# A change to a kernel

A Trainium2 kernel in Tile for eight cores. Each change is traced through the code before it is run; then its result is given, and at the end why.

## The inputs

From the reference program:

~~~python
kernel_name = 'mk_flamingo_gated_d1_seqx_r4_92af99'
~~~

The reference program's inputs, by name, type and shape, before any split over the cores:

~~~text
x: bfloat16 [4, 512, 512]
ctx_2048: bfloat16 [4, 512, 512]
g_xattn: bfloat16 [1]
g_ffn: bfloat16 [1]
L0_xattn_Wq: bfloat16 [512, 512]
L0_xattn_bq: bfloat16 [512]
L0_xattn_Wk: bfloat16 [512, 512]
L0_xattn_bk: bfloat16 [512]
L0_xattn_Wv: bfloat16 [512, 512]
L0_xattn_bv: bfloat16 [512]
L0_xattn_Wo: bfloat16 [512, 512]
L0_xattn_bo: bfloat16 [512]
L0_ffn_weight: bfloat16 [512, 512]
L0_ffn_scale_weight: bfloat16 [512]
L0_ffn_bias: bfloat16 [512]
~~~

## The kernel

This version passes the check below.

~~~python
import concourse.bass as bass
import concourse.tile as tile
from concourse import mybir
from concourse.replica_groups import get_cc_xor_peer_info
BF = mybir.dt.bfloat16
F32 = mybir.dt.float32
ALU = mybir.AluOpType
ACTF = mybir.ActivationFunctionType
AX = mybir.AxisListType
GROUP = [list(range(8))]
ALL8 = ("core_a", "core_b", "hbm")
def input_shard_spec():
    return {
        "x": (("core_a", "core_b"), "hbm", None),
        "ctx_2048": (("core_a", "core_b"), "hbm", None),
        "L0_xattn_Wq": (ALL8, None),
        "L0_xattn_Wk": (ALL8, None),
        "L0_xattn_Wv": (ALL8, None),
        "L0_xattn_Wo": (ALL8, None),
        "L0_ffn_weight": (ALL8, None),
        "L0_ffn_scale_weight": (ALL8,),
    }
def kernel(tc, ins, outs):
    nc = tc.nc
    ET = mybir.EngineType
    out = outs[0]
    with (
        tc.sbuf_pool(name="const", bufs=1) as cst,
        tc.sbuf_pool(name="work", bufs=2) as wk,
        tc.psum_pool(name="ptr", bufs=2) as ptr,
        tc.psum_pool(name="pmm", bufs=4) as pmm,
        tc.psum_pool(name="pres", bufs=2) as pres,
    ):
        x_flat = ins["x"][:, :, :].flatten_outer_dims().rearrange("(t p) d -> p t d", p=128)
        c_flat = ins["ctx_2048"][:, :, :].flatten_outer_dims().rearrange("(t p) d -> p t d", p=128)
        ctx = cst.tile([128, 2, 512], BF, name="ctx")
        xs = cst.tile([128, 2, 512], BF, name="xs")
        wkeys = {"k": "L0_xattn_Wk", "q": "L0_xattn_Wq", "v": "L0_xattn_Wv", "o": "L0_xattn_Wo", "f": "L0_ffn_weight"}
        wn = {k: cst.tile([128, 256], BF, name="wn_" + k) for k in wkeys}
        gg = cst.tile([128, 2], BF, name="gg")
        scr = cst.tile([128, 1], BF, name="scr")
        bias = cst.tile([128, 512], BF, name="bias")
        bias2 = cst.tile([128, 512], BF, name="bias2")
        wT = {k: cst.tile([128, 8, 256], BF, name="wT_" + k) for k in wkeys}
        recv = [cst.tile([128, 8, w], BF, name="recv%d" % i) for i, w in enumerate((512, 256, 256))]
        shared = [wT[k][:] for k in wkeys] + [r[:] for r in recv]
        with tc.collective(replica_groups=GROUP, shared_outs=shared, sems=10) as cc, tc.manual_schedule():
            def load_w(k):
                nc.sync.dma_start(out=wn[k][:], in_=ins[wkeys[k]][:, :].rearrange("o (h f) -> h o f", h=2))
            load_w("k")
            load_w("q")
            nc.sync.dma_start(out=ctx[:], in_=c_flat)
            nc.sync.dma_start(out=xs[:], in_=x_flat)
            load_w("v")
            load_w("o")
            load_w("f")
            nc.sync.dma_start(out=scr[:], in_=ins["L0_ffn_scale_weight"][:].unsqueeze(0).unsqueeze(2)
                              .broadcast_to([2, 64, 1]))
            ident = cst.tile([128, 128], BF, name="ident")
            mL = cst.tile([128, 4, 2, 16], BF, name="mL")
            mR = cst.tile([128, 16, 2, 16], BF, name="mR")
            epsv = cst.tile([128, 1], F32, name="epsv")
            negid = cst.tile([128, 128], BF, name="negid")
            blk1 = cst.tile([128, 128], BF, name="blk1")
            nc.vector.memset(ident[:], 0.0)
            nc.vector.memset(mR[:], 0.0)
            nc.vector.memset(bias[:], 0.0)
            nc.vector.memset(mL[:], 0.0)
            nc.vector.memset(epsv[:], 1e-5)
            nc.vector.memset(blk1[:], 0.0)
            for r in range(4):
                nc.vector.memset(blk1[32 * r:32 * r + 32, 32 * r:32 * r + 32], 1.0)
            nc.gpsimd.affine_select(out=ident[:], in_=ident[:], compare_op=ALU.not_equal, fill=1.0,
                                    base=0, pattern=[[-1, 128]], channel_multiplier=1)
            nc.vector.memset(bias2[:], 0.0)
            for i, k in enumerate("kqv"):
                nc.gpsimd.dma_start(out=bias[i:i + 1, :], in_=ins["L0_xattn_b" + k][:].unsqueeze(0))
            nc.sync.dma_start(out=bias2[0:1, :], in_=ins["L0_xattn_bo"][:].unsqueeze(0))
            nc.sync.dma_start(out=bias2[1:2, :], in_=ins["L0_ffn_bias"][:].unsqueeze(0))
            nc.vector.tensor_scalar(negid[:], ident[:], -1.0, None, op0=ALU.mult)
            tg = cst.tile([128, 2], F32, name="tg")
            gsel = cst.tile([128, 2], BF, name="gsel")
            scf = cst.tile([128, 1], F32, name="scf")
            def evac(eng, o, i):
                if eng == "a":
                    nc.scalar.copy(o, i)
                else:
                    nc.vector.tensor_copy(o, i)
            incs = []
            def share(k, sem, src, eng, paired):
                ps = ptr.tile([128, 4, 64], BF, name="tr", tag="tr")
                for c in range(2):
                    nc.tensor.transpose(ps[:, 2 * c:2 * c + 2, :].rearrange("p h o -> p (h o)"),
                                        src[:, c * 128:(c + 1) * 128], ident[:])
                ws = cst.tile([128, 4, 64], BF, name="ws_" + k)
                if paired:
                    evac(eng, ws[:].rearrange("p c (d e) -> p c d e", e=2), ps[:].rearrange("p c (e d) -> p c d e", e=2))
                else:
                    evac(eng, ws[:], ps[:])
                n = cc.remote_dma_broadcast_einops(wT[k][:], ws[:].rearrange("p c o -> p (c o)"),
                                                   remote_sem=sem, repeat="R p f -> S p R f")
                incs.append((sem, n, k))
            def wap(k, c):
                return wT[k][:].rearrange("p r (c o) -> p r c o", c=4)[:, :, (c % 2) * 2 + c // 2, :]
            def transpose_act(src, eng, name):
                dst = wk.tile([128, 4, 128], BF, name=name, tag=name)
                ps = ptr.tile([128, 4, 128], BF, name="tr", tag="tr")
                for c in range(4):
                    nc.tensor.transpose(ps[:, c, :], src[:, c * 128:(c + 1) * 128], ident[:])
                evac(eng, dst[:], ps[:])
                return dst
            def stats(src):
                st = wk.tile([128, 6], F32, name="st", tag="st")
                nc.vector.bn_stats(st[:], src)
                return moments(st[:])
            def moments(st):
                mv = wk.tile([128, 2], F32, name="mv", tag="mv")
                lv = wk.tile([128, 1], F32, name="lv", tag="lv")
                rs = wk.tile([128, 1], F32, name="rs", tag="rs")
                nc.vector.bn_aggr(mv[:], st)
                nc.scalar.activation(lv[:], mv[:, 1:2], ACTF.Ln, bias=epsv[:])
                nc.scalar.activation(rs[:], lv[:], ACTF.Exp, scale=-0.5)
                return mv, rs
            def project(actT, k, bi, name, eng="a"):
                ps = pmm.tile([128, 512], F32, name="mm", tag="mm")
                mms = [lambda c=c: nc.tensor.matmul(ps[:], actT[:, c, :], wap(k, c), start=c == 0, stop=False,
                                                    skip_group_check=True) for c in range(4)]
                mms.append(lambda: nc.tensor.matmul(
                    ps[:], ident[:, bi:bi + 1].broadcast_to([128, 128]),
                    bias[:].rearrange("p (a e d) -> p a d e", e=2, d=32), start=False, stop=True,
                    skip_group_check=True))
                def copy_out():
                    nat = wk.tile([128, 512], BF, name=name, tag=name)
                    evac(eng, nat[:], ps[:])
                    return nat
                return mms, copy_out
            def run(mms):
                for f in mms:
                    f()
            def to_heads(nat, name):
                o = wk.tile([128, 32, 16], BF, name=name, tag=name)
                nc.vector.transpose(o[:].rearrange("p t h -> p (t h)").bitcast(F32).rearrange("p (t a) -> p a t", a=8),
                                    nat[:].bitcast(F32).rearrange("p (a d) -> p a d", d=32))
                return o
            def v_pairs(vt):
                v2 = wk.tile([128, 16, 32], BF, name="v2", tag="v2")
                nc.vector.transpose(v2[:], vt[:].rearrange("p (a t) h -> p a (t h)", t=2))
                return v2
            def mask():
                s = pmm.tile([128, 16, 32], F32, name="mm", tag="mm")
                nc.tensor.matmul(s[:].rearrange("p a c -> p (a c)"), mL[:].rearrange("p r t h -> p (r t h)"),
                                 mR[:].rearrange("p a t g -> p (a t g)"), start=True, stop=True, skip_group_check=True)
                return s
            def quads(body):
                for p in range(16):
                    for r in range(4):
                        body(p, slice(32 * r, 32 * r + 32))
            def scores(s, qT, kT):
                q = qT[:].rearrange("p t h -> p (t h)")
                k = kT[:].rearrange("p t h -> p (t h)")
                quads(lambda p, rr: nc.tensor.matmul(s[rr, p, :], q[rr, 32 * p:32 * p + 32], k[rr, 32 * p:32 * p + 32],
                                                     start=False, stop=True, skip_group_check=True))
            def rowmax(s):
                mx = wk.tile([128, 16], BF, name="mx", tag="mx")
                nc.vector.tensor_reduce(mx[:], s[:], axis=AX.X, op=ALU.max)
                return mx
            def expo(s, mx):
                nc.tensor.matmul(s[:], negid[:], mx[:].unsqueeze(2).broadcast_to([128, 16, 32]), start=False,
                                 stop=True, skip_group_check=True)
                pr = wk.tile([128, 8, 32, 2], BF, name="pr", tag="pr")
                nc.scalar.activation(pr[:].rearrange("p a c e -> p a e c"),
                                     s[:].rearrange("p (a e) c -> p a e c", e=2), ACTF.Exp)
                return pr
            def p_transpose(pr):
                pT = wk.tile([128, 8, 32, 2], BF, name="pT", tag="pT")
                nc.vector.transpose(pT[:].rearrange("p a c e -> p (a c e)").bitcast(F32),
                                    pr[:].rearrange("p a c e -> p (a c e)").bitcast(F32))
                return pT
            def log_sums(pT):
                sm = pmm.tile([128, 512], F32, name="mm", tag="mm")
                nc.tensor.matmul(sm[:], blk1[:], pT[:].rearrange("p a c e -> p (a c e)"), start=True, stop=True)
                ls = wk.tile([128, 512], F32, name="ls", tag="ls")
                nc.scalar.activation(ls[:], sm[:], ACTF.Ln)
                return ls
            def inv(ls):
                rc = wk.tile([128, 8, 2, 32], F32, name="rc", tag="rc")
                nc.scalar.activation(rc[:].rearrange("p a e c -> p a c e"),
                                     ls[:].rearrange("p (a c e) -> p a c e", a=8, e=2), ACTF.Exp, scale=-1.0)
                return rc
            def pv_mm(vP, pT):
                pv = pmm.tile([128, 512], F32, name="mm", tag="mm")
                quads(lambda p, rr: nc.tensor.matmul(pv[rr, 32 * p:32 * p + 32], vP[rr, p, :], pT[rr, p // 2, :, p % 2],
                                                     start=True, stop=True, skip_group_check=True))
                return pv
            def attn_nat(pv, rc):
                o = wk.tile([128, 8, 32, 2], BF, name="o", tag="o")
                nc.vector.tensor_mul(o[:].rearrange("p a t e -> p t a e"),
                                     pv[:].rearrange("p (t a e) -> p t a e", a=8, e=2),
                                     rc[:].rearrange("p x y c -> p (x y c)").rearrange("p (t a e) -> p t a e", a=8, e=2))
                an = wk.tile([128, 512], BF, name="an", tag="an")
                nc.vector.transpose(an[:].bitcast(F32), o[:].rearrange("p a t e -> p (a t e)").bitcast(F32))
                return an
            res = [pres.tile([128, 512], F32, name="res", tag="res") for _ in range(2)]
            def warm(n):
                for _ in range(n):
                    nc.tensor.matmul(res[1][:], ident[:], mR[:].rearrange("p a t g -> p (a t g)"),
                                     start=True, stop=True, skip_group_check=True)
            nc.scalar.preload_act_table_set("natural_log_exp_and_others")
            warm(1)
            share("k", cc.sems[0], wn["k"], "v", True)
            share("q", cc.sems[1], wn["q"], "a", True)
            nc.gpsimd.dma_start(out=gg[:, 0:1], in_=ins["g_xattn"][:].unsqueeze(0).broadcast_to([128, 1]))
            nc.gpsimd.dma_start(out=gg[:, 1:2], in_=ins["g_ffn"][:].unsqueeze(0).broadcast_to([128, 1]))
            warm(2)
            cT = [transpose_act(ctx[:, t, :], "va"[t], "cT") for t in range(2)]
            share("v", cc.sems[2], wn["v"], "a", True)
            nc.gpsimd.affine_select(out=mL[:], in_=mL[:], compare_op=ALU.not_equal, fill=1.0,
                                    base=0, pattern=[[0, 4], [-1, 2], [0, 16]], channel_multiplier=1)
            nc.gpsimd.affine_select(out=mR[:], in_=mR[:], compare_op=ALU.not_equal, fill=-1e30,
                                    base=-1, pattern=[[0, 16], [1, 2], [0, 16]], channel_multiplier=1)
            xn = []
            st = [stats(xs[:, t, :]) for t in range(2)]
            for t in range(2):
                mv, rs = st[t]
                n = wk.tile([128, 512], BF, name="xn", tag="xn")
                nc.vector.tensor_scalar(n[:], xs[:, t, :], mv[:, 0:1], rs[:], op0=ALU.subtract, op1=ALU.mult)
                xn.append(n)
            def skip(ps, t, lo, hi):
                nc.tensor.matmul(ps, ident[:], xs[:, t, lo:hi], start=True, stop=False, skip_group_check=True)
            skip(res[0][:], 0, 0, 512)
            skip(res[1][:, 0:256], 1, 0, 256)
            for i, k in enumerate("kqv"):
                cc.wait_inc(incs[i][0], incs[i][1], acquire=[wT[k][:]])
            mk0, ck0 = project(cT[0], "k", 0, "kn")
            run(mk0)
            kn0 = ck0()
            xT0 = transpose_act(xn[0], "a", "xT")
            xT1 = transpose_act(xn[1], "v", "xT")
            mq0, cq0 = project(xT0, "q", 1, "qn")
            run(mq0)
            kT0 = to_heads(kn0, "kT")
            qn0 = cq0()
            mv0, cv0 = project(cT[0], "v", 2, "vn")
            run(mv0)
            qT0 = to_heads(qn0, "qT")
            s0 = mask()
            scores(s0, qT0, kT0)
            vn0 = cv0()
            mk1, ck1 = project(cT[1], "k", 0, "kn")
            run(mk1[:3])
            mx0 = rowmax(s0)
            pr0 = expo(s0, mx0)
            run(mk1[3:])
            vt0 = to_heads(vn0, "vt")
            vP0 = v_pairs(vt0)
            kn1 = ck1()
            mq1, cq1 = project(xT1, "q", 1, "qn")
            run(mq1[:3])
            pT0 = p_transpose(pr0)
            ls0 = log_sums(pT0)
            pv0 = pv_mm(vP0, pT0)
            run(mq1[3:])
            gm = cst.tile([128, 2], F32, name="gm")
            nc.vector.tensor_scalar(gm[:], gg[:], 40.0, None, op0=ALU.min)
            nc.scalar.activation(gm[:], gm[:], ACTF.Exp, scale=2.0)
            kT1 = to_heads(kn1, "kT")
            nc.vector.tensor_scalar(gm[:], gm[:], 1.0, None, op0=ALU.add)
            nc.vector.reciprocal(gm[:], gm[:])
            nc.vector.tensor_scalar(tg[:], gm[:], -2.0, 1.0, op0=ALU.mult, op1=ALU.add)
            rc0 = inv(ls0)
            qn1 = cq1()
            nc.vector.tensor_mul(scf[:], scr[:], tg[:, 1:2])
            nc.vector.tensor_mul(gsel[:], ident[:, 0:2], tg[:])
            wos = cst.tile([128, 256], BF, name="wos")
            wfs = cst.tile([128, 256], BF, name="wfs")
            nc.vector.tensor_scalar(wos[:].rearrange("p (a d e) -> p a d e", d=32, e=2),
                                    wn["o"][:].rearrange("p (a e d) -> p a d e", d=32, e=2), tg[:, 0:1], None,
                                    op0=ALU.mult)
            nc.vector.tensor_scalar(wfs[:], wn["f"][:], scf[:], None, op0=ALU.mult)
            share("o", cc.sems[3], wos, "v", False)
            share("f", cc.sems[3], wfs, "v", False)
            cc.wait_inc(cc.sems[3], incs[3][1] + incs[4][1], acquire=[wT["o"][:], wT["f"][:]])
            an0 = attn_nat(pv0, rc0)
            qT1 = to_heads(qn1, "qT")
            mv1, cv1 = project(cT[1], "v", 2, "vn")
            run(mv1)
            s1 = mask()
            scores(s1, qT1, kT1)
            aT0 = transpose_act(an0, "a", "aT")
            vn1 = cv1()
            mx1 = rowmax(s1)
            pr1 = expo(s1, mx1)
            vt1 = to_heads(vn1, "vt")
            pT1 = p_transpose(pr1)
            vP1 = v_pairs(vt1)
            def add_rows(ps, lo, hi, actT, k):
                i = "of".index(k)
                nc.tensor.matmul(ps, gsel[:, i:i + 1].broadcast_to([128, 128]), bias2[:, lo:hi],
                                 start=False, stop=False, skip_group_check=True)
                for c in range(4):
                    nc.tensor.matmul(ps, actT[:, c, :], wap(k, c)[:, lo // 64:hi // 64, :],
                                     start=False, stop=c == 3, skip_group_check=True)
            add_rows(res[0][:], 0, 512, aT0, "o")
            ls1 = log_sums(pT1)
            pv1 = pv_mm(vP1, pT1)
            def ln2(parts):
                st = wk.tile([128, len(parts), 6], F32, name="st2", tag="st2")
                for i, (ps, lo, hi) in enumerate(parts):
                    nc.vector.bn_stats(st[:, i, :], ps)
                mv, rs = moments(st[:])
                def normalise():
                    xn2 = wk.tile([128, 512], BF, name="xn2", tag="xn2")
                    for ps, lo, hi in parts:
                        nc.vector.tensor_scalar(xn2[:, lo:hi], ps, mv[:, 0:1], rs[:], op0=ALU.subtract, op1=ALU.mult)
                    return xn2
                return normalise
            norm0 = ln2([(res[0][:], 0, 512)])
            rc1 = inv(ls1)
            x20 = norm0()
            an1 = attn_nat(pv1, rc1)
            x2T0 = transpose_act(x20, "a", "x2T")
            aT1 = transpose_act(an1, "a", "aT")
            add_rows(res[0][:], 0, 512, x2T0, "f")
            nc.scalar.copy(recv[0][:, 0, :], res[0][:])
            resb = pmm.tile([128, 512], F32, name="mm", tag="mm")
            skip(resb[:, 0:256], 1, 256, 512)
            parts = [(res[1][:, 0:256], 0, 256), (resb[:, 0:256], 256, 512)]
            for ps, lo, hi in parts:
                add_rows(ps, lo, hi, aT1, "o")
            ov = out[:, :, :].flatten_outer_dims().rearrange("(r t p) f -> t p r f", r=8, t=2)
            def send(t, buf, cols, near, far):
                for arm in tc.SwitchCoreId([ET.Pool, ET.SP]):
                    rank = arm.logical % 8
                    if rank:
                        peer = get_cc_xor_peer_info(arm.logical, rank, node_id_4=arm.node_id_4)
                        cc.remote_dma(buf[:, rank, :], buf[:, 0, :], remote_sem=near if rank < 4 else far,
                                      pid=peer.peer_pid, routing_id=peer.peer_routing_id,
                                      dma_engine_mask=peer.peer_dma_mask)
                    else:
                        for sem, lo, hi in ((near, 1, 4), (far, 4, 8)):
                            total = 0
                            for r in range(lo, hi):
                                peer = get_cc_xor_peer_info(arm.logical + r, r, node_id_4=arm.node_id_4)
                                total += bin(peer.peer_dma_mask).count("1")
                            cc.wait_inc(sem, total, acquire=[buf[:, lo:hi, :]])
                        for lo, hi in ((0, 4), (4, 8)):
                            nc.sync.dma_start(out=ov[t][:, lo:hi, slice(*cols)], in_=buf[:, lo:hi, :])
            send(0, recv[0], (0, 512), cc.sems[4], cc.sems[5])
            x21 = ln2(parts)()
            x2T1 = transpose_act(x21, "a", "x2T")
            add_rows(*parts[0], x2T1, "f")
            nc.scalar.copy(recv[1][:, 0, :], parts[0][0])
            add_rows(*parts[1], x2T1, "f")
            nc.vector.tensor_copy(recv[2][:, 0, :], parts[1][0])
            send(1, recv[1], (0, 256), cc.sems[6], cc.sems[7])
            send(1, recv[2], (256, 512), cc.sems[8], cc.sems[9])
~~~

## The check

Each version is built for the chip and then run in the instruction-level simulator with its race detector on. The run must end, and the outputs must be finite and agree with the reference within bounds. A version can fail by a data race, a semaphore race, a deadlock, NaN or inf, wrong values, a read of memory that it has not written, or a refusal by the build. The simulator fills memory that was never written with NaN and refuses most reads of bytes that still belong to an earlier tile. Tile gives a tile its slot at its first write; tiles of one tag take their slots in the order in which the code first writes them, while other ready work may be reordered; a deadlock over slots is found when the kernel is built. The race detector takes semaphore waits and drains, with what follows from them, as order. Queue order serves between TensorE's matmuls and transposes, except in the row-tile case below; on another engine it does not order a compute instruction's write after an earlier compute instruction's read, whatever the distance. It also counts as data races, when nothing orders them, two engines on one PSUM bank and 32-partition quadrant, reads included; two matmuls from different row tiles of one tiling mode into one bank and quadrant; and two Pool instructions in which different Q7 cores both read or both write the same 16 partitions, the cores being counted from each operand's start partition. A wait on an engine's compute instruction covers its earlier compute instructions. Most reads of SBUF or PSUM bytes last written under another tensor's name are refused, padding included.

## Change 1, to the kernel above

~~~diff
--- before.py
+++ after.py
@@ -39,12 +39,12 @@
         wn = {k: cst.tile([128, 256], BF, name="wn_" + k) for k in wkeys}
         gg = cst.tile([128, 2], BF, name="gg")
         scr = cst.tile([128, 1], BF, name="scr")
-        bias = cst.tile([128, 512], BF, name="bias")
+        bias = [cst.tile([128, 512], BF, name="bias%d" % i) for i in range(3)]
         bias2 = cst.tile([128, 512], BF, name="bias2")
         wT = {k: cst.tile([128, 8, 256], BF, name="wT_" + k) for k in wkeys}
         recv = [cst.tile([128, 8, w], BF, name="recv%d" % i) for i, w in enumerate((512, 256, 256))]
         shared = [wT[k][:] for k in wkeys] + [r[:] for r in recv]
-        with tc.collective(replica_groups=GROUP, shared_outs=shared, sems=10) as cc, tc.manual_schedule():
+        with tc.collective(replica_groups=GROUP, shared_outs=shared, sems=11) as cc, tc.manual_schedule():
             def load_w(k):
                 nc.sync.dma_start(out=wn[k][:], in_=ins[wkeys[k]][:, :].rearrange("o (h f) -> h o f", h=2))
             load_w("k")
@@ -64,7 +64,8 @@
             blk1 = cst.tile([128, 128], BF, name="blk1")
             nc.vector.memset(ident[:], 0.0)
             nc.vector.memset(mR[:], 0.0)
-            nc.vector.memset(bias[:], 0.0)
+            for b in bias:
+                nc.vector.memset(b[:], 0.0)
             nc.vector.memset(mL[:], 0.0)
             nc.vector.memset(epsv[:], 1e-5)
             nc.vector.memset(blk1[:], 0.0)
@@ -74,10 +75,14 @@
                                     base=0, pattern=[[-1, 128]], channel_multiplier=1)
             nc.vector.memset(bias2[:], 0.0)
             for i, k in enumerate("kqv"):
-                nc.gpsimd.dma_start(out=bias[i:i + 1, :], in_=ins["L0_xattn_b" + k][:].unsqueeze(0))
+                nc.gpsimd.dma_start(out=bias[i][0:1, :], in_=ins["L0_xattn_b" + k][:].unsqueeze(0))
             nc.sync.dma_start(out=bias2[0:1, :], in_=ins["L0_xattn_bo"][:].unsqueeze(0))
             nc.sync.dma_start(out=bias2[1:2, :], in_=ins["L0_ffn_bias"][:].unsqueeze(0))
             nc.vector.tensor_scalar(negid[:], ident[:], -1.0, None, op0=ALU.mult)
+            halves = cst.tile([128, 128], F32, name="halves")
+            for h in range(2):
+                nc.vector.tensor_add(halves[:, 64 * h:64 * h + 64], ident[:, 0:64], ident[:, 64:128])
+            nc.vector.tensor_scalar(halves[:], halves[:], 0.5, None, op0=ALU.mult)
             tg = cst.tile([128, 2], F32, name="tg")
             gsel = cst.tile([128, 2], BF, name="gsel")
             scf = cst.tile([128, 1], F32, name="scf")
@@ -109,26 +114,32 @@
                     nc.tensor.transpose(ps[:, c, :], src[:, c * 128:(c + 1) * 128], ident[:])
                 evac(eng, dst[:], ps[:])
                 return dst
+            mvs = []
             def stats(src):
                 st = wk.tile([128, 6], F32, name="st", tag="st")
                 nc.vector.bn_stats(st[:], src)
                 return moments(st[:])
             def moments(st):
-                mv = wk.tile([128, 2], F32, name="mv", tag="mv")
+                mv = cst.tile([128, 2], F32, name="mv%d" % len(mvs))
+                mvs.append(mv)
                 lv = wk.tile([128, 1], F32, name="lv", tag="lv")
                 rs = wk.tile([128, 1], F32, name="rs", tag="rs")
                 nc.vector.bn_aggr(mv[:], st)
                 nc.scalar.activation(lv[:], mv[:, 1:2], ACTF.Ln, bias=epsv[:])
                 nc.scalar.activation(rs[:], lv[:], ACTF.Exp, scale=-0.5)
                 return mv, rs
-            def project(actT, k, bi, name, eng="a"):
+            def project(actT, k, bi, name, eng="a", early=False):
                 ps = pmm.tile([128, 512], F32, name="mm", tag="mm")
-                mms = [lambda c=c: nc.tensor.matmul(ps[:], actT[:, c, :], wap(k, c), start=c == 0, stop=False,
-                                                    skip_group_check=True) for c in range(4)]
-                mms.append(lambda: nc.tensor.matmul(
-                    ps[:], ident[:, bi:bi + 1].broadcast_to([128, 128]),
-                    bias[:].rearrange("p (a e d) -> p a d e", e=2, d=32), start=False, stop=True,
-                    skip_group_check=True))
+                mms = [lambda c=c: nc.tensor.matmul(ps[:], actT()[:, c, :], wap(k, c), start=c == 0 and not early,
+                                                    stop=c == 3 and early, skip_group_check=True) for c in range(4)]
+                def add_bias():
+                    nc.tensor.matmul(ps[:], ident[:, 0:1].broadcast_to([128, 128]),
+                                     bias[bi][:].rearrange("p (a e d) -> p a d e", e=2, d=32), start=early,
+                                     stop=not early, skip_group_check=True)
+                if early:
+                    add_bias()
+                else:
+                    mms.append(add_bias)
                 def copy_out():
                     nat = wk.tile([128, 512], BF, name=name, tag=name)
                     evac(eng, nat[:], ps[:])
@@ -213,120 +224,145 @@
             nc.gpsimd.dma_start(out=gg[:, 1:2], in_=ins["g_ffn"][:].unsqueeze(0).broadcast_to([128, 1]))
             warm(2)
             cT = [transpose_act(ctx[:, t, :], "va"[t], "cT") for t in range(2)]
+            mv0, rs0 = stats(xs[:, 0, :])
             share("v", cc.sems[2], wn["v"], "a", True)
             nc.gpsimd.affine_select(out=mL[:], in_=mL[:], compare_op=ALU.not_equal, fill=1.0,
                                     base=0, pattern=[[0, 4], [-1, 2], [0, 16]], channel_multiplier=1)
             nc.gpsimd.affine_select(out=mR[:], in_=mR[:], compare_op=ALU.not_equal, fill=-1e30,
                                     base=-1, pattern=[[0, 16], [1, 2], [0, 16]], channel_multiplier=1)
-            xn = []
-            st = [stats(xs[:, t, :]) for t in range(2)]
-            for t in range(2):
-                mv, rs = st[t]
+            def normalise(t, mv, rs):
                 n = wk.tile([128, 512], BF, name="xn", tag="xn")
                 nc.vector.tensor_scalar(n[:], xs[:, t, :], mv[:, 0:1], rs[:], op0=ALU.subtract, op1=ALU.mult)
-                xn.append(n)
+                return n
             def skip(ps, t, lo, hi):
                 nc.tensor.matmul(ps, ident[:], xs[:, t, lo:hi], start=True, stop=False, skip_group_check=True)
+            xT = []
+            mk0, ck0 = project(lambda: cT[0], "k", 0, "kn", early=True)
+            mk1, ck1 = project(lambda: cT[1], "k", 0, "kn", early=True)
+            mq0, cq0 = project(lambda: xT[0], "q", 1, "qn", early=True)
+            mq1, cq1 = project(lambda: xT[1], "q", 1, "qn", early=True)
             skip(res[0][:], 0, 0, 512)
             skip(res[1][:, 0:256], 1, 0, 256)
             for i, k in enumerate("kqv"):
                 cc.wait_inc(incs[i][0], incs[i][1], acquire=[wT[k][:]])
-            mk0, ck0 = project(cT[0], "k", 0, "kn")
             run(mk0)
+            mv1, rs1 = stats(xs[:, 1, :])
             kn0 = ck0()
-            xT0 = transpose_act(xn[0], "a", "xT")
-            xT1 = transpose_act(xn[1], "v", "xT")
-            mq0, cq0 = project(xT0, "q", 1, "qn")
+            xn0 = normalise(0, mv0, rs0)
+            xT.append(transpose_act(xn0, "v", "xT"))
+            xn1 = normalise(1, mv1, rs1)
             run(mq0)
+            qn0 = cq0()
             kT0 = to_heads(kn0, "kT")
-            qn0 = cq0()
-            mv0, cv0 = project(cT[0], "v", 2, "vn")
-            run(mv0)
+            gm = cst.tile([128, 2], F32, name="gm")
+            nc.vector.tensor_scalar(gm[:], gg[:], 40.0, None, op0=ALU.min)
+            nc.scalar.activation(gm[:], gm[:], ACTF.Exp, scale=2.0)
+            xT.append(transpose_act(xn1, "a", "xT"))
+            mvv0, cv0 = project(lambda: cT[0], "v", 2, "vn")
+            run(mvv0)
+            s0 = mask()
             qT0 = to_heads(qn0, "qT")
-            s0 = mask()
+            nc.vector.tensor_scalar(gm[:], gm[:], 1.0, None, op0=ALU.add)
+            nc.vector.reciprocal(gm[:], gm[:])
+            nc.vector.tensor_scalar(tg[:], gm[:], -2.0, 1.0, op0=ALU.mult, op1=ALU.add)
+            nc.vector.tensor_mul(scf[:], scr[:], tg[:, 1:2])
+            nc.vector.tensor_mul(gsel[:], ident[:, 0:2], tg[:])
             scores(s0, qT0, kT0)
             vn0 = cv0()
-            mk1, ck1 = project(cT[1], "k", 0, "kn")
-            run(mk1[:3])
+            run(mk1)
+            kn1 = ck1()
+            wos = cst.tile([128, 256], BF, name="wos")
+            nc.vector.tensor_scalar(wos[:].rearrange("p (a d e) -> p a d e", d=32, e=2),
+                                    wn["o"][:].rearrange("p (a e d) -> p a d e", d=32, e=2), tg[:, 0:1], None,
+                                    op0=ALU.mult)
+            wf6 = cst.tile([128, 6], F32, name="wf6")
+            wfm = cst.tile([128, 2], F32, name="wfm")
+            wfs = cst.tile([128, 256], BF, name="wfs")
+            vt0 = to_heads(vn0, "vt")
             mx0 = rowmax(s0)
             pr0 = expo(s0, mx0)
-            run(mk1[3:])
-            vt0 = to_heads(vn0, "vt")
             vP0 = v_pairs(vt0)
-            kn1 = ck1()
-            mq1, cq1 = project(xT1, "q", 1, "qn")
-            run(mq1[:3])
+            run(mq1)
             pT0 = p_transpose(pr0)
             ls0 = log_sums(pT0)
             pv0 = pv_mm(vP0, pT0)
-            run(mq1[3:])
-            gm = cst.tile([128, 2], F32, name="gm")
-            nc.vector.tensor_scalar(gm[:], gg[:], 40.0, None, op0=ALU.min)
-            nc.scalar.activation(gm[:], gm[:], ACTF.Exp, scale=2.0)
-            kT1 = to_heads(kn1, "kT")
-            nc.vector.tensor_scalar(gm[:], gm[:], 1.0, None, op0=ALU.add)
-            nc.vector.reciprocal(gm[:], gm[:])
-            nc.vector.tensor_scalar(tg[:], gm[:], -2.0, 1.0, op0=ALU.mult, op1=ALU.add)
             rc0 = inv(ls0)
             qn1 = cq1()
-            nc.vector.tensor_mul(scf[:], scr[:], tg[:, 1:2])
-            nc.vector.tensor_mul(gsel[:], ident[:, 0:2], tg[:])
-            wos = cst.tile([128, 256], BF, name="wos")
-            wfs = cst.tile([128, 256], BF, name="wfs")
-            nc.vector.tensor_scalar(wos[:].rearrange("p (a d e) -> p a d e", d=32, e=2),
-                                    wn["o"][:].rearrange("p (a e d) -> p a d e", d=32, e=2), tg[:, 0:1], None,
-                                    op0=ALU.mult)
-            nc.vector.tensor_scalar(wfs[:], wn["f"][:], scf[:], None, op0=ALU.mult)
-            share("o", cc.sems[3], wos, "v", False)
-            share("f", cc.sems[3], wfs, "v", False)
-            cc.wait_inc(cc.sems[3], incs[3][1] + incs[4][1], acquire=[wT["o"][:], wT["f"][:]])
-            an0 = attn_nat(pv0, rc0)
+            kT1 = to_heads(kn1, "kT")
+            nc.vector.bn_stats(wf6[:], wn["f"][:])
+            nc.vector.bn_aggr(wfm[:], wf6[:])
+            share("o", cc.sems[3], wos, "a", False)
             qT1 = to_heads(qn1, "qT")
-            mv1, cv1 = project(cT[1], "v", 2, "vn")
-            run(mv1)
             s1 = mask()
             scores(s1, qT1, kT1)
+            mps = ptr.tile([128, 512], F32, name="tr", tag="tr")
+            nc.tensor.matmul(mps[:, 0:1], halves[:], wfm[:, 0:1], start=True, stop=True)
+            an0 = attn_nat(pv0, rc0)
+            mvv1, cv1 = project(lambda: cT[1], "v", 2, "vn")
+            run(mvv1)
+            nc.vector.tensor_copy(wfm[:, 1:2], mps[:, 0:1])
+            nc.vector.tensor_scalar(wfs[:], wn["f"][:], wfm[:, 1:2], scf[:], op0=ALU.subtract, op1=ALU.mult)
             aT0 = transpose_act(an0, "a", "aT")
+            share("f", cc.sems[4], wfs, "v", False)
+            for i, k in ((3, "o"), (4, "f")):
+                cc.wait_inc(incs[i][0], incs[i][1], acquire=[wT[k][:]])
+            mx1 = rowmax(s1)
             vn1 = cv1()
-            mx1 = rowmax(s1)
             pr1 = expo(s1, mx1)
             vt1 = to_heads(vn1, "vt")
+            def add_bias2(ps, lo, hi, i, stop):
+                nc.tensor.matmul(ps, gsel[:, i:i + 1].broadcast_to([128, 128]), bias2[:, lo:hi],
+                                 start=False, stop=stop, skip_group_check=True)
+            def add_o(ps, lo, hi, aT):
+                add_bias2(ps, lo, hi, 0, False)
+                for c in range(4):
+                    nc.tensor.matmul(ps, aT[:, c, :], wap("o", c)[:, lo // 64:hi // 64, :],
+                                     start=False, stop=c == 3, skip_group_check=True)
+            add_o(res[0][:], 0, 512, aT0)
+            vP1 = v_pairs(vt1)
             pT1 = p_transpose(pr1)
-            vP1 = v_pairs(vt1)
-            def add_rows(ps, lo, hi, actT, k):
-                i = "of".index(k)
-                nc.tensor.matmul(ps, gsel[:, i:i + 1].broadcast_to([128, 128]), bias2[:, lo:hi],
-                                 start=False, stop=False, skip_group_check=True)
-                for c in range(4):
-                    nc.tensor.matmul(ps, actT[:, c, :], wap(k, c)[:, lo // 64:hi // 64, :],
-                                     start=False, stop=c == 3, skip_group_check=True)
-            add_rows(res[0][:], 0, 512, aT0, "o")
             ls1 = log_sums(pT1)
             pv1 = pv_mm(vP1, pT1)
-            def ln2(parts):
+            def shifted(t, parts, mv, name):
+                nm = wk.tile([128, 1], F32, name="nm", tag="nm")
+                nc.gpsimd.tensor_scalar(nm[:], mv[:, 0:1], -1.0, 1.0, op0=ALU.mult, op1=ALU.mult)
+                rb = wk.tile([128, 512], BF, name="rb", tag="rb")
+                for ps, lo, hi in parts:
+                    nc.scalar.activation(rb[:, lo:hi], ps, ACTF.Identity, bias=nm[:])
+                return rb
+            def moments2(parts):
                 st = wk.tile([128, len(parts), 6], F32, name="st2", tag="st2")
                 for i, (ps, lo, hi) in enumerate(parts):
                     nc.vector.bn_stats(st[:, i, :], ps)
-                mv, rs = moments(st[:])
-                def normalise():
-                    xn2 = wk.tile([128, 512], BF, name="xn2", tag="xn2")
-                    for ps, lo, hi in parts:
-                        nc.vector.tensor_scalar(xn2[:, lo:hi], ps, mv[:, 0:1], rs[:], op0=ALU.subtract, op1=ALU.mult)
-                    return xn2
-                return normalise
-            norm0 = ln2([(res[0][:], 0, 512)])
+                return moments(st[:])[1]
+            def residual(parts):
+                rf = wk.tile([128, 512], F32, name="rf", tag="rf")
+                for ps, lo, hi in parts:
+                    add_bias2(ps, lo, hi, 1, True)
+                for ps, lo, hi in parts:
+                    nc.scalar.copy(rf[:, lo:hi], ps)
+                return rf
+            def ffn(ps, lo, hi, rT):
+                for c in range(4):
+                    nc.tensor.matmul(ps, rT[:, c, :], wap("f", c)[:, lo // 64:hi // 64, :],
+                                     start=c == 0, stop=c == 3, skip_group_check=True)
+            part0 = [(res[0][:], 0, 512)]
+            rb0 = shifted(0, part0, mv0, "rb")
+            rsd0 = moments2(part0)
             rc1 = inv(ls1)
-            x20 = norm0()
+            r2T0 = transpose_act(rb0, "a", "rT")
+            rf0 = residual(part0)
             an1 = attn_nat(pv1, rc1)
-            x2T0 = transpose_act(x20, "a", "x2T")
+            f0 = pmm.tile([128, 512], F32, name="mm", tag="mm")
+            ffn(f0[:], 0, 512, r2T0)
             aT1 = transpose_act(an1, "a", "aT")
-            add_rows(res[0][:], 0, 512, x2T0, "f")
-            nc.scalar.copy(recv[0][:, 0, :], res[0][:])
+            nc.vector.scalar_tensor_tensor(out=recv[0][:, 0, :], in0=f0[:], scalar=rsd0[:], in1=rf0[:],
+                                           op0=ALU.mult, op1=ALU.add)
             resb = pmm.tile([128, 512], F32, name="mm", tag="mm")
             skip(resb[:, 0:256], 1, 256, 512)
             parts = [(res[1][:, 0:256], 0, 256), (resb[:, 0:256], 256, 512)]
             for ps, lo, hi in parts:
-                add_rows(ps, lo, hi, aT1, "o")
+                add_o(ps, lo, hi, aT1)
             ov = out[:, :, :].flatten_outer_dims().rearrange("(r t p) f -> t p r f", r=8, t=2)
             def send(t, buf, cols, near, far):
                 for arm in tc.SwitchCoreId([ET.Pool, ET.SP]):
@@ -345,12 +381,15 @@
                             cc.wait_inc(sem, total, acquire=[buf[:, lo:hi, :]])
                         for lo, hi in ((0, 4), (4, 8)):
                             nc.sync.dma_start(out=ov[t][:, lo:hi, slice(*cols)], in_=buf[:, lo:hi, :])
-            send(0, recv[0], (0, 512), cc.sems[4], cc.sems[5])
-            x21 = ln2(parts)()
-            x2T1 = transpose_act(x21, "a", "x2T")
-            add_rows(*parts[0], x2T1, "f")
-            nc.scalar.copy(recv[1][:, 0, :], parts[0][0])
-            add_rows(*parts[1], x2T1, "f")
-            nc.vector.tensor_copy(recv[2][:, 0, :], parts[1][0])
-            send(1, recv[1], (0, 256), cc.sems[6], cc.sems[7])
-            send(1, recv[2], (256, 512), cc.sems[8], cc.sems[9])
+            rb1 = shifted(1, parts, mv1, "rb")
+            rsd1 = moments2(parts)
+            r2T1 = transpose_act(rb1, "a", "rT")
+            rf1 = residual(parts)
+            fs = [pmm.tile([128, 512], F32, name="mm", tag="mm") for _ in range(2)]
+            for i, (ps, lo, hi) in enumerate(parts):
+                ffn(fs[i][:, 0:256], lo, hi, r2T1)
+                nc.vector.scalar_tensor_tensor(out=recv[1 + i][:, 0, :], in0=fs[i][:, 0:256], scalar=rsd1[:],
+                                               in1=rf1[:, lo:hi], op0=ALU.mult, op1=ALU.add)
+            send(0, recv[0], (0, 512), cc.sems[5], cc.sems[6])
+            send(1, recv[1], (0, 256), cc.sems[7], cc.sems[8])
+            send(1, recv[2], (256, 512), cc.sems[9], cc.sems[10])
~~~

### Trace

1. The diff in order.
   - `bias` becomes three tiles. `sems` goes from 10 to 11. The memsets and bias DMAs follow, each DMA into row 0 of its own tile.
   - `halves` [128,128] F32 is new, built on DVE.
   - `moments` puts `mv` in `cst` under names `mv0`..`mv3`.
   - `project` takes a lambda and gains `early` (bias first with `start=True`).
   - The middle is reordered: four early projections, gate arithmetic moved up, `wf6`/`wfm`/`mps` new, "o" and "f" on sems 3 and 4.
   - `ln2` and `add_rows` give way to `shifted`, `moments2`, `residual` and `ffn` (tags nm, rb, rf, rT).
   - All three sends now stand at the end, on sems 5 to 10.

2. PSUM space. `ptr` 2 + `pmm` 4 + `pres` 2 is 8 banks. `mps` [128,512] F32 is 2048 bytes per partition, one bank, so tag "tr" still fits its padded slots. SBUF growth is a few KiB.

3. Do the early projections starve tag "mm"? The first writes are mk0, mk1, mq0, mq1, which fill all four slots. The fifth is `mvv0` and the sixth `s0`. Before them the code emits `kn0 = ck0()` and `qn0 = cq0()`, the last readers of mk0 and mq0. `s0` must not need mk1's slot, since `run(mk1)` stands after `scores(s0, ...)` on the tensor queue. Slots come from a free pool, so the fifth and sixth take those of mk0 and mq0. Seventh and eighth are `sm` and `pv0`: by then `vn0`, `kn1` and `pr0` have released three, and only mq1 is live. Then `s1` and `mvv1` follow `ls0`, `qn1` and `an0`. The next pair is `sm` and `pv1`: `vn1` and `pr1` have released theirs. `f0` and `resb` come after `an1`; the two of `fs` come with only `resb` live. No cycle.

4. Tag "tr", two slots. Around the new tile the order is `share("o")`, `mps`, `aT0`, `share("f")`. `aT0` takes the slot of "o", released by its ScalarE copy. `share("f")` takes that of `mps`, released by `tensor_copy(wfm[:, 1:2], mps[:, 0:1])`. That copy needs only the matmul, issued earlier, whose inputs are DVE results emitted before it. DVE reaches the copy after `an0`, which needs `pv0` and `rc0`, both earlier. The queues advance.

5. Are early accumulations damaged? `add_bias` has `start=early`, then the four matmuls use `start=c == 0 and not early`, that is False. The Trainium skill's PSUM page says a first matmul clears written bits over its bank and quadrants and later ones accumulate. Each projection has its own bank, no other group starts in it in between, and the bias covers all 512 columns. The sum is the same five terms.

6. Bias content. `ident[:, 0:1]` broadcast selects row 0 of `bias[bi]`; rows 1 to 127 are memset to zero. `bi` 0, 1, 2 match k, q, v. Lambdas: `xT[0]` is appended before `run(mq0)`, `xT[1]` before `run(mq1)`. Names `mv0`, `mv1` now hold the statistics, and the v projections are `mvv0`, `mvv1`, so `shifted(0, part0, mv0, ...)` receives the moments.

7. Is the mean removal right? (x − m)·W equals x·(W − rowmean W). `wn["f"]` holds output row o in partitions o and 64 + o, 256 columns each. `halves[p, m]` is 0.5 where p ≡ m mod 64, so `mps[m]` = 0.5·(mean of one half + mean of the other), the 512-column mean. `wfs` = (w − mean)·scf. Any constant shift per row of x drops out, so subtracting `mv0`'s mean, the mean of x, before bf16 rounding is harmless. The factor `rsd0` is applied after the matmul, per token partition. The finite differences are bf16 rounding only.

8. Does the residual include what it should, and do the statistics exclude the FFN bias? `add_o` adds bias2 row 0 and the o product. `shifted` and `moments2` read `res[0]`; `residual` then adds row 1 through `gsel[:, 1:2]` and copies to `rf`. Tile orders that write after both reads, and ScalarE against DVE on the bank. Final value: f0·rsd + rf, matching x + attention + gated FFN.

9. Legality. `scalar_tensor_tensor` has one PSUM tensor (`f0`), one SBUF tensor and an SBUF scalar; all start at partition 0. `nm` on GpSimd touches only SBUF. `Identity` is among the cheap functions that the skill's ScalarE page puts in every table set. The `mps` matmul has both operands F32, N = 1. `tensor_scalar` for `wfs` has two F32 pointer scalars. `bn_stats` covers 256 columns.

10. First writers. `gm` reads `gg`, both columns loaded by DMA. `scf` reads `scr`, loaded by DMA. `rb` and `rf` are covered by 0:512 or by 0:256 plus 256:512. `wfm` is written by `bn_aggr`, then column 1 overwritten, read after. `mv0` to `mv3` sit in separate tiles and are not recycled before `nm` reads them. `rs0` and `rs1` are consumed by `normalise` before `rsd0` and `rsd1` reuse their tag.

11. Queue order for the gates: ScalarE does `qn0`, gm's Exp, then xT1; DVE does kT0, gm's min, qT0, then the +1. Neither waits on something later. `vt0` waits on `vn0`, which precedes `kn1` and `pr0` on ScalarE; `mx0` follows. No crossing.

12. Semaphores. k, q, v use 0 to 2, o uses 3, f uses 4, and the sends use 5/6, 7/8, 9/10; the top index 10 fits `sems=11`. `incs[3]` and `incs[4]` are o and f in append order, each waited on its own semaphore with its own count. The sends come after every `recv` write; peers write slots 1 to 7, core 0 writes slot 0.

13. Weighing. No fault was found. The riskiest new access is `s0`'s bank while mk1 and mq1 still hold partial sums; `qn0 = cq0()` before `s0 = mask()` frees the bank it needs. Remaining doubt lies in builder rules for the new operands. The forecast is a pass.

Verdict before the run: it passes the check (chance of passing: 83 in 100).

### Result

The version deadlocked.

~~~text
concourse.bass_interp.DeadlockException: Deadlock detected!
Tile bias2_121 (needed by I-164, InstMemset from kernel.py::76) is waiting for a slot of tag 'bias2' (without tag= or offset=, a tile's tag is its name) of pool 'const' (bufs=1); all of that tag's slots are held by bias2_120.
Tile tr_206 (needed by I-207, InstMatmult from kernel.py::114) is waiting for a slot of tag 'tr' (without tag= or offset=, a tile's tag is its name) of pool 'ptr' (bufs=2); all of that tag's slots are held by tr_182, tr_199.
If the tiles on a line above must be live at the same time, raise bufs= for their tag or give some of them another tag.
Core 0, ins I-168, InstDMACopy from kernel.py::79 deadlocked waiting for instruction I-164, InstMemset from kernel.py::76 to complete in instruction I-168
Core 0, ins I-169, InstDMACopy from kernel.py::80 deadlocked waiting for instruction I-164, InstMemset from kernel.py::76 to complete in instruction I-169
Core 0, ins I-169, InstDMACopy from kernel.py::80 deadlocked waiting for instruction I-168, InstDMACopy from kernel.py::79 to start in instruction I-169
Core 0, ins I-170, InstTensorScalarPtr from kernel.py::81 deadlocked waiting for instruction I-164, InstMemset from kernel.py::76 to start in instruction I-170
Core 0, ins I-172, InstTensorTensor from kernel.py::84 deadlocked waiting for instruction I-170, InstTensorScalarPtr from kernel.py::81 to start in instruction I-172
Core 0, ins I-173, InstTensorTensor from kernel.py::84 deadlocked waiting for instruction I-172, InstTensorTensor from kernel.py::84 to start in instruction I-173
Core 0, ins I-174, InstTensorScalarPtr from kernel.py::85 deadlocked waiting for instruction I-173, InstTensorTensor from kernel.py::84 to complete in instruction I-174
Core 0, ins I-174, InstTensorScalarPtr from kernel.py::85 deadlocked waiting for instruction I-172, InstTensorTensor from kernel.py::84 to complete in instruction I-174
[cut]
~~~

## Trying a fix

The first line of the message has `bias2_121`, needed by I-164, the memset at line 76, waiting for the one slot of tag 'bias2', held by `bias2_120`. In `const` a tile's tag is its name. The change's `name="bias%d" % i` over `range(3)` gives `bias0`, `bias1` and `bias2`, and the old tile is also `name="bias2"`. The v bias is written first and is read only in the v projections, far behind that memset on DVE. The second line likely follows: I-207 at line 114 wants a third "tr" tile, while copies queued on DVE behind I-164 have not run; the message is cut. Both tiles must live together, so the repair can supply separate tags (or raise `bufs=` for the shared one). Renaming the three new tiles does so at the changed line. The names `mv%d` and `recv%d` meet no other.

~~~diff
--- before.py
+++ after.py
@@ -40,5 +40,5 @@
         gg = cst.tile([128, 2], BF, name="gg")
         scr = cst.tile([128, 1], BF, name="scr")
-        bias = [cst.tile([128, 512], BF, name="bias%d" % i) for i in range(3)]
+        bias = [cst.tile([128, 512], BF, name="bias_qkv%d" % i) for i in range(3)]
         bias2 = cst.tile([128, 512], BF, name="bias2")
         wT = {k: cst.tile([128, 8, 256], BF, name="wT_" + k) for k in wkeys}
~~~

Tags `bias_qkv0` to `bias_qkv2` and `bias2` then each have one tile, so I-164 gets its slot and the DVE copies behind it can free tag "tr". The rename costs one more 1 KiB slot per partition, far below the SBUF limit. Recounting "mm" and "tr" finds no further cycle. A fault hidden by this early stop, in `mps`, the Pool `nm` or the late sends, remains the main risk. Chance of passing: 86 in 100.

The patched version passed the check.

The run confirms that distinct names for the three `bias` tiles cure the fault; the patched version was not run on a chip. It keeps the whole change, adds no order and gives up no overlap, only one more 1 KiB slot per partition. The printed names show no second collision to mend. That the "tr" wait followed from the stalled DVE queue was given as likely; it is borne out in that no such wait remains.

## Why change 1 failed

A tile without `tag=` or `offset=` takes its name as its tag, and a tag with bufs=1 holds one live tile at a time. The rule comes from the message itself. The second tile of a tag must wait for the last use of the first, and here that use, the v projections, needs VectorE work that `tc.manual_schedule()` keeps behind the waiting memset. Before the change the tiles were named `bias` and `bias2`, one per tag, so neither waited for the other.

On a chip. The build stops while the instructions are being ordered, so no program exists and nothing reaches a chip.

The trace in hindsight. Step 1 noted that `bias` "becomes three tiles" but never expanded the format string against the next printed line. Step 6 checked what the bias tiles hold and took them for separate storage. Step 2 counted PSUM slots and only the size of the SBUF growth, and steps 3 and 4 searched "mm" and "tr" for cycles but not 'const', where bufs=1 leaves no spare slot. Step 4's "The queues advance" therefore failed, since the DVE queue had already stopped at the `bias2` memset.

Step 3's count for "mm" before `sm` holds. Its one slip is to put `s1` after `an0`: the code writes `s1 = mask()` before `an0`, and only `mvv1` follows it. That is harmless, since `s1` needs one slot and `pv0` is then the only live tile of the tag. Step 10's separate tiles for `mv0` to `mv3` and step 12's semaphore count hold, and the patched version passed with both unchanged.

To carry over. When a change adds or renames tiles, expand every name and compare it with the other tags of that pool, because without `tag=` or `offset=` a tile's tag is its name. Tiles of one tag share that tag's `bufs` slots, so at bufs=1 two of them cannot be live at once.
